# A change to a kernel

A Trainium2 kernel in raw Bass for eight cores. Each change is traced through the code before it is run; then its result is given, and at the end why.

## The inputs

From the reference program:

~~~python
kernel_name = 'mk_seq_postln_d1_jaxref_1024_b21275'
def setup_inputs(seed: int = 0):
    np.random.seed(seed)
    _w = jnp.asarray
    def _L0_attn_setup():
        import jax, jax.numpy as jnp
        import numpy as np
        B, S, D, K = (4, 4096, 1024, 64)
        key = jax.random.key(seed)
        kx, kq, kk, kv, ko = jax.random.split(key, 5)
        scale = 1.0 / np.sqrt(D)
        return {'x': jax.random.normal(kx, (B, S, D), dtype=jnp.float32), 'Wq': jax.random.uniform(kq, (K, D), dtype=jnp.float32, minval=-scale, maxval=scale), 'Wk': jax.random.uniform(kk, (K, D), dtype=jnp.float32, minval=-scale, maxval=scale), 'Wv': jax.random.uniform(kv, (K, D), dtype=jnp.float32, minval=-scale, maxval=scale), 'Wo': jax.random.uniform(ko, (D, K), dtype=jnp.float32, minval=-1.0 / np.sqrt(K), maxval=1.0 / np.sqrt(K))}
    _L0_attn_in = _L0_attn_setup()
    def _L0_ffn_setup():
        import jax, jax.numpy as jnp
        import numpy as np
        B, S, H, E, K, F = (4, 2048, 1024, 8, 512, 4096)
        key = jax.random.key(seed)
        k0, k1, k2, k3 = jax.random.split(key, 4)
        sc = lambda d: 1.0 / np.sqrt(d).astype(np.float32)
        return {'x': jax.random.normal(k0, (B, S, H), jnp.float32), 'Wg': jax.random.normal(k1, (E, H), jnp.float32) * sc(H), 'W1': jax.random.normal(k2, (E, H, F), jnp.float32) * sc(H), 'b1': jnp.zeros((E, F), jnp.float32), 'W2': jax.random.normal(k3, (E, F, H), jnp.float32) * sc(F), 'b2': jnp.zeros((E, H), jnp.float32)}
    _L0_ffn_in = _L0_ffn_setup()
    _d = {
        "L0_attn_x": _L0_attn_in["x"],
        "L0_attn_Wq": _L0_attn_in["Wq"],
        "L0_attn_Wk": _L0_attn_in["Wk"],
        "L0_attn_Wv": _L0_attn_in["Wv"],
        "L0_attn_Wo": _L0_attn_in["Wo"],
        "L0_ffn_Wg": _L0_ffn_in["Wg"],
        "L0_ffn_W1": _L0_ffn_in["W1"],
        "L0_ffn_b1": _L0_ffn_in["b1"],
        "L0_ffn_W2": _L0_ffn_in["W2"],
        "L0_ffn_b2": _L0_ffn_in["b2"],
    }
    _x0 = _d["L0_attn_x"]
    _d["L0_attn_x"] = jax.random.normal(jax.random.fold_in(jax.random.key(seed), 1), (8, 2048, 1024), dtype=_x0.dtype)
    del _x0
    return _d
~~~

## The kernel

This version passes the check below. Parts that the changes do not touch are left out, as marked.

~~~python
import numpy as np
import ml_dtypes
import concourse.bass as bass
import concourse.mybir as mybir
from concourse.bass_utils import run_bass_kernel_spmd
from contextlib import ExitStack
F32 = mybir.dt.float32
BF16 = mybir.dt.bfloat16
I32 = mybir.dt.int32
AF = mybir.ActivationFunctionType
ALU = mybir.AluOpType
IOA = bass.IndirectOffsetOnAxis
AX = mybir.AxisListType.X
S = 2048
D = 1024
HT = 8
E = 8
F = 4096
FT = 32
QD = 64
KSEL = 512
NCH = S // 128
NG = 4
NS = KSEL // 128
EPS = 1e-5
# ... lines 26 to 31 left out
AM_OFF = [0, 512, 896, 1152]
# ... lines 33 to 42 left out
def build_program():
    nc = bass.Bass("TRN2", target_bir_lowering=False)
    def din(name, shape, dt=F32):
        return nc.dram_tensor(name, shape, dt, kind="ExternalInput").ap()
    x_d = din("x", [S, D])
    xT_d = din("xT", [NG, 128, HT * 512])
    wkvq_d = din("wkvq", [128, HT * 192])
    woN_d = din("woN", [128, HT * QD])
    woT_d = din("woT", [QD, D])
    wg_d = din("wg", [128, HT * 32])
    w1_d = din("w1", [E, 8, 128, 4096])
    w2_d = din("w2", [E, 2, 4, 128, 4096])
# ... lines 55 to 61 stand in the diff
    x1bf = nc.dram_tensor("x1bf", [S, D], BF16, kind="Internal").ap()
    with ExitStack() as st_:
        def sb(name, shape, dt=F32):
            return st_.enter_context(nc.sbuf_tensor(name, shape, dt))
        def sem(name):
            return st_.enter_context(nc.semaphore(name))
        big0 = sb("big0", [128, FT * 512], BF16)
        ring = sb("ring", [128, RING, 4096], BF16)
        exT2 = [sb(f"exT{i}", [128, HT * KSEL], BF16) for i in range(2)]
# ... lines 71 to 75 left out
        slot = [ring[:, i, :].rearrange("p (j f) -> p j f", j=HT) for i in range(RING)]
        xTf = [big0[:, 8192 * i:8192 * (i + 1)].bitcast(F32).rearrange(
            "p (k t) -> p k t", k=HT) for i in range(2)]
        xTb = [exT2[i][:].rearrange("p (k t) -> p k t", k=HT) for i in range(2)]
        def two_slots(i):
            return ring[:, i:i + 2, :].rearrange("p s f -> p (s f)").bitcast(F32)
        xn = [outsb[:]] + [two_slots(i).rearrange("p (c d) -> p c d", d=D)
# ... lines 83 to 85 left out
        xsel = [t.bitcast(F32).rearrange("p (c d) -> p c d", d=D)
                for t in (exg[:].rearrange("p s d -> p (s d)"), exT2[0][:])]
        pre_f = two_slots(6)
# ... lines 89 to 95 stand in the diff
        Qb = [pre_b[0:QD, 2048 + 512 * i:2560 + 512 * i] for i in range(2)]
        woT_b = pre_b[0:QD, 3072:4096]
        pick_f = pick_a[:].rearrange("p c t -> p (c t)").bitcast(F32)
        exp_k = pick_f[0:QD, 0:512]
        exp_q = pick_f[0:QD, 512:1024]
        pre_g = two_slots(4)
        num_f = pre_g[0:QD + 1, 0:512]
        wg_f = pre_g[:, 512:768].rearrange("p (k e) -> p k e", k=HT)
        wg_c = pre_g[:, 768:1024].rearrange("p (k e) -> p k e", k=HT)
        mean_w = pre_g[:, 1024:1152]
        pre_h = pre_g[:, 1152:2560].bitcast(BF16)
        amb = pre_h[:, 0:1280]
        num_b = pre_h[0:QD, 1280:1792]
        kvt = pre_h[:, 1792:2312].rearrange("p (c m) -> p c m", c=4)
        sq_scr = sb("sq_scr", [128, D], BF16)
        state_f = sb("state_f", [QD, QD + 1])
        kv_b = sb("kv_b", [QD, QD + 1], BF16)
        wg_s = sb("wg_s", [128, 32])
        wg_m = sb("wg_m", [128, 32])
        gw_e = sb("gw_e", [QD + 1, 9])
# ... lines 116 to 119 left out
        rden = sb("rden", [128, NCH])
# ... lines 121 to 127 left out
        sums = sb("sums", [128, NCH, 2])
        ssq = sb("ssq", [128, NCH])
        mean1 = sb("mean1", [128, NCH])
        msq1 = sb("msq1", [128, NCH])
        var1 = sb("var1", [128, NCH])
        ln1 = sb("ln1", [128, NCH])
        rstd1 = sb("rstd1", [128, NCH])
# ... lines 135 to 155 left out
        gsum = sb("gsum", [128, NS])
        G2 = [sb(f"G{i}", [128, NS]) for i in range(2)]
        idx2 = [sb(f"idx{i}", [128, NS], I32) for i in range(2)]
# ... lines 159 to 165 stand in the diff
        same = cb[:, 640:768]
# ... lines 167 to 176 stand in the diff
        rstd2 = sb("rstd2", [128, NCH])
        shift2 = sb("shift2", [128, NCH])
        fin = e_sb[:].rearrange("p c e -> p (c e)")
        fin_st = fin[:, 0:48].rearrange("p (s v) -> p s v", s=NS)
        fin_mv = fin[:, 48:56].rearrange("p (s v) -> p s v", s=NS)
        fin_ln = fin[:, 56:60]
        fin_rstd = fin[:, 60:64]
        fin_shift = fin[:, 64:68]
# ... lines 185 to 200 stand in the diff
        s_woTb = sem("s_woTb")
        s_wgs = sem("s_wgs")
        s_wgm = sem("s_wgm")
        s_wgc = sem("s_wgc")
# ... lines 205 to 210 stand in the diff
        s_exp = sem("s_exp")
        s_vb = sem("s_vb")
        s_part = sem("s_part")
        s_feat = sem("s_feat")
        s_kvt = sem("s_kvt")
        s_kvts = sem("s_kvts")
        s_am = sem("s_am")
        s_amb = sem("s_amb")
        s_num = sem("s_num")
        s_numf = sem("s_numf")
        s_numb = sem("s_numb")
        s_st = sem("s_st")
        s_kvs = sem("s_kvs")
        s_gd = sem("s_gd")
        s_lgx = sem("s_lgx")
        s_del = sem("s_del")
        s_x1p = sem("s_x1p")
        s_sq = sem("s_sq")
        s_var = sem("s_var")
        s_ln = sem("s_ln")
        s_rstd = sem("s_rstd")
# ... lines 232 to 274 left out
        def _(sync):
            def load_xT(g):
                if g >= 2:
                    sync.wait_ge(s_gx, g - 1)
                sync.dma_start(out=xTf[g % 2].rearrange("p k t -> p (k t)"),
                               in_=xT_d[g]).then_inc(s_xT[g], 16)
            def load_xn(g):
                sync.dma_start(
# ... lines 283 to 291 stand in the diff
            load_xT(3)
            load_xn(2)
            load_xn(3)
            for g in range(NG):
                sync.wait_ge(s_norm, 4 * (g + 1))
                sync.dma_start(
                    out=x1acc[512 * g:512 * (g + 1), :].rearrange("(c p) d -> p c d", p=128),
                    in_=xn[g]).then_inc(s_x1st, 16)
# ... lines 300 to 311 left out
        def _(gpsimd):
            def wload(gi):
                e, k = divmod(gi, NPC)
                if gi >= RING:
                    gpsimd.wait_ge(s_tffn, piece_done(gi - RING))
                src = w1_d[e, k] if k < 8 else w2_d[e, (k - 8) // 4, (k - 8) % 4]
                gpsimd.dma_start(out=ring[:, gi % RING, :],
                                 in_=src).then_inc(s_wld[gi % RING], 16)
# ... lines 320 to 333 left out
            def scatter_adds(e):
# ... lines 335 to 337 left out
                for sN in range(NS):
                    gpsimd.indirect_dma_start(
                        x1acc, IOA(idx2[e % 2][:, sN:sN + 1], 0),
                        outsb[:, sN, :], None,
                        compute_op=ALU.add,
                    ).then_inc(s_gsc, 16)
            gpsimd.wait_ge(s_woT, 16)
# ... lines 345 to 351 stand in the diff
                                         rstd1[:, c:c + 1], nmr1[:, c:c + 1],
                                         ALU.mult, ALU.add).then_inc(s_norm, 1)
                gpsimd.wait_ge(s_norm, 4 * (g + 1))
# ... lines 355 to 365 stand in the diff
            wload(7)
            gpsimd.wait_ge(s_x1st, 16 * NG)
            for gi in range(8, RING):
                wload(gi)
            for gi in range(RING, E * NPC):
                e, k = divmod(gi - RING, NPC)
                wload(gi)
# ... lines 373 to 391 left out
                    outsb[:, sN, :], None,
                ).then_inc(s_fout, 16)
# ... lines 394 to 463 stand in the diff
                    tensor.matmul(bank[5][0:QD + 1, :], kv_b[:], Qb[g % 2],
                                  start=True, stop=False)
                tensor.wait_ge(s_kvts, g + 1)
                tensor.wait_ge(s_amb, 4 * g + 4)
                for j in range(4):
                    n = 128 * (4 - j)
                    mm = tensor.matmul(bank[5][0:QD + 1, 128 * j:512], kvt[:, j, 64:129],
                                       amb[:, AM_OFF[j]:AM_OFF[j] + n],
# ... lines 472 to 500 stand in the diff
            for r in range(ROUNDS):
                tensor.wait_ge(s_cnt, r + 1)
# ... lines 503 to 509 left out
            tensor.transpose(bank[2][:, 0:128], slot_t, identf).then_inc(s_slotT, 1)
            def t_dispatch(e):
                tensor.wait_ge(s_pick, e + 1)
                for c in range(NCH):
                    mm = tensor.matmul(ps_gd, pick_a[:, c, :],
                                       pay[:, c, :, :].rearrange("p s v -> p (s v)"),
                                       start=(c == 0), stop=(c == NCH - 1))
                mm.then_inc(s_disp, 1)
            def t_exT(e, sN):
# ... lines 519 to 525 left out
                mm.then_inc(s_ext, 1)
# ... lines 527 to 529 left out
            for e in range(E):
# ... lines 531 to 533 left out
                for g8 in range(8):
# ... lines 535 to 538 left out
                    for jj in range(4):
# ... lines 540 to 549 left out
                        mm.then_inc(s_tffn, 1)
# ... lines 551 to 553 left out
                for hh in range(2):
                    for q in range(4):
# ... lines 556 to 559 left out
                        for i in range(NS):
# ... lines 561 to 565 left out
                            for f in range(8):
                                mm = tensor.matmul(PS4[sN][:],
# ... lines 568 to 570 left out
                            if q == 3:
                                mm = tensor.matmul(PS4[sN][:], ones_b[:],
                                                   b2bf2[e % 2][0:1, 512 * hh:512 * (hh + 1)],
                                                   start=False, stop=True)
                                mm.then_inc(s_tffn, 1)
                        if q < 3:
                            mm.then_inc(s_tffn, 1)
# ... lines 578 to 580 left out
        def _(vector):
            vcnt = [0]
            def vg(ins):
# ... lines 584 to 594 stand in the diff
                    vector.wait_ge(s_am, 4 * g)
                vector.scalar_tensor_tensor(KVb[0:QD, :], exp_k, 1.0, bank[0][0:QD, :],
                                            ALU.min, ALU.max).then_inc(s_feat, 1)
                vector.wait_ge(s_exp, 2 * g + 2)
                vector.scalar_tensor_tensor(Qb[g % 2], exp_q, 1.0, bank[1][0:QD, :],
                                            ALU.min, ALU.max).then_inc(s_feat, 1)
            def stats_a(g):
                cs = slice(4 * g, 4 * g + 4)
                vg(vector.tensor_tensor(mean1[:, cs], sums[:, cs, 0], sums[:, cs, 1], ALU.add))
                vg(vector.tensor_scalar_mul(mean1[:, cs], mean1[:, cs], 1.0 / D))
                vg(vector.tensor_tensor(msq1[:, cs], mean1[:, cs], mean1[:, cs], ALU.mult))
                vector.wait_ge(s_sq, 4 * g + 4)
                vector.scalar_tensor_tensor(var1[:, cs], ssq[:, cs], 1.0 / D, msq1[:, cs],
                                            ALU.mult, ALU.subtract).then_inc(s_var, 1)
            def stats_b(g):
                cs = slice(4 * g, 4 * g + 4)
                vector.wait_ge(s_rstd, g + 1)
                vector.scalar_tensor_tensor(nmr1[:, cs], mean1[:, cs], -1.0, rstd1[:, cs],
                                            ALU.mult, ALU.mult).then_inc(s_nmr, 1)
                vg(vector.tensor_tensor(
                    lg[:, cs, :], lgx[:, cs, :],
                    rstd1[:, cs].unsqueeze(2).broadcast_to((128, 4, E)), ALU.mult))
                vg(vector.reduce_max(lmax[:, cs].unsqueeze(2), lg[:, cs, :], AX))
                vector.tensor_tensor(
                    lg[:, cs, :], lg[:, cs, :],
                    lmax[:, cs].unsqueeze(2).broadcast_to((128, 4, E)),
                    ALU.subtract).then_inc(s_lgm, 1)
            def stats_c(g):
                cs = slice(4 * g, 4 * g + 4)
                vector.wait_ge(s_esm, g + 1)
                vg(vector.reduce_sum(esum[:, cs].unsqueeze(2), e_sb[:, cs, :], AX))
                vg(vector.reciprocal(erec[:, cs], esum[:, cs]))
                vector.tensor_tensor(
                    sm_sb[:, cs, :], e_sb[:, cs, :],
                    erec[:, cs].unsqueeze(2).broadcast_to((128, 4, E)),
                    ALU.mult).then_inc(s_sm, 1)
            vector.memset(one_row[:], 1.0)
            vector.memset(ones_b[:], 1.0)
            vector.memset(kbias[:, 0:QD], 1.0)
            vector.memset(kbias[:, QD:128], 0.0)
            vector.memset(kvt[:, :, 128:129], 1.0)
            vector.memset(mean_w, 1.0 / D)
            vg(vector.memset(gw_e[:], 0.0))
            vector.memset(gw_e[QD:QD + 1, 8:9], 1.0)
# ... lines 639 to 679 stand in the diff
                vg(vector.tensor_tensor(
                    gdr[:, cs, :], gd_ps[:, :, 0:E],
# ... lines 682 to 711 stand in the diff
                vg(vector.tensor_tensor(cand[:], thr[:].bitcast(I32).broadcast_to((128, 8)),
                                        step_s[:, r, :], ALU.bitwise_or))
                with nc.allow_low_precision(reason="counts up to 128 are exact in bf16"):
                    for k in range(1, 8):
                        ins = vector.tensor_scalar(ge[:, k - 1, :], prob,
                                                   cand[:, k:k + 1].bitcast(F32), None,
                                                   ALU.is_ge, ALU.add,
                                                   accum_out=cnt[:, k:k + 1])
                ins.then_inc(s_cnt, 1)
                vector.wait_ge(s_sum, r + 1)
                vg(vector.scalar_tensor_tensor(kept[:], bank[3][:, 0:8], float(KSEL),
                                               cand[:].bitcast(F32),
                                               ALU.is_ge, ALU.mult))
                vg(vector.reduce_max(thr[:], kept[:], AX))
            with nc.allow_low_precision(reason="counts up to 128 are exact in bf16"):
                vector.tensor_scalar(gt, prob, thr[:], None, ALU.is_gt, ALU.add,
                                     accum_out=tot[:, 0:1])
                vector.tensor_scalar(eq, prob, thr[:], None, ALU.is_equal, ALU.add,
                                     accum_out=tot[:, 1:2]).then_inc(s_tot, 1)
# ... lines 731 to 742 left out
            vector.scalar_tensor_tensor(slot_t, gt, 4096.0, eq,
                                        ALU.add, ALU.add).then_inc(s_slot, 1)
# ... lines 745 to 755 left out
            def picks(e):
# ... lines 757 to 773 left out
                vector.tensor_tensor(
# ... lines 775 to 777 left out
                    ALU.mult).then_inc(s_pick, 1)
            def slots_of(e):
# ... lines 780 to 783 left out
                vector.scalar_tensor_tensor(idx2[e % 2][:], dg[:, :, 1], 128.0,
                                            dg[:, :, 0], ALU.mult,
                                            ALU.add).then_inc(s_idx, 1)
# ... lines 787 to 790 left out
            for e in range(E - 1):
                picks(e + 1)
                slots_of(e + 1)
                for hh in range(2):
                    for i in range(NS):
# ... lines 796 to 799 left out
                        vector.tensor_scalar(outsb[:, sN, 512 * hh:512 * (hh + 1)],
                                             PS4[sN][:], G2[e % 2][:, sN:sN + 1],
                                             None, ALU.mult).then_inc(s_vffn, 1)
# ... lines 803 to 807 left out
            def shift_of(c):
                vector.wait_ge(s_rstd2, c + 1)
                vector.scalar_tensor_tensor(shift2[:, c:c + 1], mv[:, c, 0:1], -1.0,
                                            rstd2[:, c:c + 1], ALU.mult,
                                            ALU.mult).then_inc(s_shift2, 1)
            def last_half(hh, i):
# ... lines 814 to 817 left out
                vector.scalar_tensor_tensor(outsb[:, sN, hs], PS4[sN][:],
                                            G2[e % 2][:, sN:sN + 1],
                                            xsel[sN // 2][:, sN % 2, hs],
                                            ALU.mult, ALU.add).then_inc(s_vffn, 1)
# ... lines 822 to 840 left out
            for i in range(NS):
# ... lines 842 to 845 left out
                vector.scalar_tensor_tensor(fin_shift[:, sN:sN + 1], fin_mv[:, sN, 0:1], -1.0,
                                            fin_rstd[:, sN:sN + 1], ALU.mult,
# ... lines 848 to 865 stand in the diff
                scalar.activation(exp_k, bank[0][0:QD, :], AF.Exp,
                                  bias=C_NEG).then_inc(s_exp, 1)
                if g > 0:
# ... lines 869 to 874 stand in the diff
            def parts(g):
# ... lines 876 to 918 stand in the diff
                    scalar.wait_ge(s_ext, NS * e + sN + 1)
                    scalar.activation(
                        exT2[e % 2][:].rearrange("p (k s) -> p k s", k=HT)[
                            :, :, 128 * sN:128 * (sN + 1)],
# ... lines 923 to 929 stand in the diff
                    scalar.activation(h1T(kk), bank[kk % 2][:], AF.Gelu_apprx_tanh,
                                      bias=b1f[:, e, kk:kk + 1]).then_inc(s_affn, 1)
                if e + 1 < E:
                    a_exT(e + 1)
            def rstd_of(c):
                scalar.wait_ge(s_var2, c + 1)
                scalar.activation(lnv[:, c:c + 1], mv[:, c, 1:2], AF.Ln,
                                  bias=C_EPS).then_inc(s_ln2, 1)
                scalar.wait_ge(s_ln2, c + 1)
                scalar.activation(rstd2[:, c:c + 1], lnv[:, c:c + 1], AF.Exp,
                                  scale=-0.5).then_inc(s_rstd2, 1)
            rstd_of(0)
            for c in range(NCH):
# ... lines 943 to 945 left out
                scalar.activation(x2[:, c, :], x2[:, c, :], AF.Identity,
                                  bias=shift2[:, c:c + 1],
                                  scale=rstd2[:, c:c + 1]).then_inc(s_norm2, 1)
            def fin_rstd_of(i):
                sN = S_ORDER[1][i]
                scalar.wait_ge(s_fvar, i + 1)
                scalar.activation(fin_ln[:, sN:sN + 1], fin_mv[:, sN, 1:2], AF.Ln,
                                  bias=C_EPS).then_inc(s_fln, 1)
                scalar.wait_ge(s_fln, i + 1)
                scalar.activation(fin_rstd[:, sN:sN + 1], fin_ln[:, sN:sN + 1], AF.Exp,
                                  scale=-0.5).then_inc(s_frstd, 1)
            for i in range(NS):
# ... lines 958 to 960 left out
                scalar.activation(outsb[:, sN, :], outsb[:, sN, :], AF.Identity,
                                  bias=fin_shift[:, sN:sN + 1],
                                  scale=fin_rstd[:, sN:sN + 1]).then_inc(s_fnorm, 1)
    return nc
def _consts():
    i = np.arange(128)
    bf = ml_dtypes.bfloat16
    triu = (i[:, None] <= i[None, :]).astype(np.float32)
    cmask = np.concatenate([triu, np.ones((128, 384), np.float32)], axis=1)
    same = i[:, None] % E == i[None, :] % E
    before = same & (i[:, None] // E < i[None, :] // E)
    t = i[:, None] + 128 * np.arange(NCH)[None, :]
# ... lines 973 to 981 stand in the diff
def _rows_by_tile(w):
    n, m = w.shape
    return np.ascontiguousarray(
        w.reshape(n // 128, 128, m).transpose(1, 0, 2)).reshape(128, -1)
def _w1_tiles(w1):
    w = np.asarray(w1).reshape(E, 8, 128, 8, 512)
    return np.ascontiguousarray(w.transpose(0, 3, 2, 1, 4)).reshape(E, 8, 128, 4096)
def _w2_tiles(w2):
    w = np.asarray(w2).reshape(E, 4, 8, 128, 2, 512)
    return np.ascontiguousarray(w.transpose(0, 4, 1, 3, 2, 5)).reshape(E, 2, 4, 128, 4096)
def kernel(L0_attn_x, L0_attn_Wq, L0_attn_Wk, L0_attn_Wv, L0_attn_Wo,
           L0_ffn_Wg, L0_ffn_W1, L0_ffn_b1, L0_ffn_W2, L0_ffn_b2):
    x = np.asarray(L0_attn_x)
# ... lines 995 to 1018 left out
~~~

## The check

Each version is built for the chip and then run in the instruction-level simulator with its race detector on. The run must end, and the outputs must be finite and agree with the reference within bounds. A version can fail by a data race, a semaphore race, a deadlock, NaN or inf, wrong values, a read of memory that it has not written, or a refusal by the build. The simulator fills memory that was never written with NaN and refuses most reads of bytes that still belong to an earlier tile. The race detector takes semaphore waits and drains, with what follows from them, as order. Queue order serves between TensorE's matmuls and transposes, except in the row-tile case below; on another engine it does not order a compute instruction's write after an earlier compute instruction's read, whatever the distance. It also counts as data races, when nothing orders them, two engines on one PSUM bank and 32-partition quadrant, reads included; two matmuls from different row tiles of one tiling mode into one bank and quadrant; and two Pool instructions in which different Q7 cores both read or both write the same 16 partitions, the cores being counted from each operand's start partition. A wait on an engine's compute instruction covers its earlier compute instructions. Most reads of SBUF or PSUM bytes last written under another tensor's name are refused, padding included.

## Change 1, to the kernel above

~~~diff
--- before.py
+++ after.py
@@ -55,7 +55,7 @@
     b1_d = din("b1", [128, E * FT])
     b2_d = din("b2", [E, D])
     cb_d = din("cb", [128, 1060], BF16)
-    cf_d = din("cf", [128, 138])
+    cf_d = din("cf", [128, 128])
     step_d = din("step", [128, ROUNDS * 8], I32)
     out_d = nc.dram_tensor("out", [S, D], F32, kind="ExternalOutput").ap()
     x1acc = nc.dram_tensor("x1acc", [S, D], F32, kind="Internal").ap()
@@ -89,7 +89,7 @@
         wkvq_f = pre_f[:, 0:1536]
         woT_f = pre_f[0:QD, 1536:2560]
         woN_f = pre_f[:, 2560:3072].rearrange("p (k m) -> p k m", k=HT)
-        part = [pre_f[:, 3072 + 512 * i:3584 + 512 * i] for i in range(2)]
+        part = [pre_f[:, 3072 + 128 * i:3200 + 128 * i] for i in range(2)]
         pre_b = exg[:].rearrange("p s d -> p (s d)")
         wkvq_b = pre_b[:, 0:1536].rearrange("p (k m) -> p k m", k=HT)
         KVb = pre_b[:, 1536:2048]
@@ -159,7 +159,8 @@
         b1f = sb("b1f", [128, E, FT])
         b2bf2 = [sb(f"b2bf{i}", [1, D], BF16) for i in range(2)]
         cb = sb("cb_s", [128, 1060], BF16)
-        cf = sb("cf_s", [128, 138])
+        cf = sb("cf_s", [128, 128])
+        cns = sb("cns", [128, 2])
         step_s = sb("step_s", [128, ROUNDS, 8], I32)
         identb = cb[:, 0:128]
         cmask = cb[:, 128:640]
@@ -167,10 +168,9 @@
         before = cb[:, 768:896]
         ids_sb = cb[:, 896:928].rearrange("p (c t) -> p c t", t=2)
         iota_s = cb[:, 928:1060]
-        identf = cf[:, 0:128]
-        sel32 = cf[:, 128:136]
-        C_EPS = cf[:, 136:137]
-        C_NEG = cf[0:QD, 137:138]
+        identf = cf[:]
+        C_EPS = cns[:, 0:1]
+        C_NEG = cns[0:QD, 1:2]
         half_st = sb("half_st", [128, NCH, 12])
         mv = sb("mv", [128, NCH, 2])
         lnv = sb("lnv", [128, NCH])
@@ -185,16 +185,26 @@
         bank = [st_.enter_context(nc.psum_tensor(f"bank{i}", [128, 512], F32))
                 for i in range(8)]
         kvt_ps = bank[7][:, 0:256].bitcast(BF16)
-        gd_ps = bank[7][:, 256:292].rearrange("p (c e) -> p c e", e=9)
-        xg_ps = bank[7][:, 320:352].rearrange("p (c e) -> p c e", e=E)
+        am_ps = [bank[3][:, 0:512], bank[4][:, 0:384], bank[7][:, 256:512], bank[4][:, 384:512]]
+        gx_ps = bank[2][:, 0:128]
+        st_ps = bank[2][0:QD, 128:128 + QD + 1]
+        xt_ps = bank[2][:, 256:384]
+        xg_ps = xt_ps.rearrange("p (c m) -> p c m", m=32)[:, :, 0:E]
+        gd_ps = bank[2][:, 384:420].rearrange("p (c e) -> p c e", e=9)
+        gw_ps = bank[2][0:QD, 420:428]
+        wm_ps = bank[2][:, 428:460]
         ps_gd = bank[4][:, 0:5 * NS]
         ps_ex = [bank[5][:].bitcast(BF16), bank[6][:].bitcast(BF16)]
         PS4 = [bank[2], bank[3], bank[0], bank[1]]
         s_wkvq = sem("s_wkvq")
         s_xT = [sem(f"s_xT{g}") for g in range(NG)]
+        s_xTh = sem("s_xTh")
+        s_wg = sem("s_wg")
+        s_woN = sem("s_woN")
+        s_step = sem("s_step")
+        s_b1 = sem("s_b1")
         s_xn = [sem(f"s_xn{g}") for g in range(NG)]
         s_cst = sem("s_cst")
-        s_wsm = sem("s_wsm")
         s_woT = sem("s_woT")
         s_init = sem("s_init")
         s_wb = sem("s_wb")
@@ -205,6 +215,7 @@
         s_gw = sem("s_gw")
         s_gwe = sem("s_gwe")
         s_xTb = sem("s_xTb")
+        s_xTc = sem("s_xTc")
         s_kv = sem("s_kv")
         s_q = sem("s_q")
         s_gx = sem("s_gx")
@@ -283,9 +294,19 @@
                     out=xn[g],
                     in_=x_d[512 * g:512 * (g + 1), :].rearrange("(c p) d -> p c d", p=128),
                 ).then_inc(s_xn[g], 16)
+            sync.dma_start(out=wg_f.rearrange("p k e -> p (k e)"),
+                           in_=wg_d).then_inc(s_wg, 16)
             sync.dma_start(out=wkvq_f, in_=wkvq_d).then_inc(s_wkvq, 16)
-            load_xT(0)
+            for h, s_half in ((0, s_xT[0]), (1, s_xTh)):
+                sync.dma_start(
+                    out=xTf[0][:, 4 * h:4 * h + 4, :].rearrange("p k t -> p (k t)"),
+                    in_=xT_d[0, :, 2048 * h:2048 * (h + 1)]).then_inc(s_half, 16)
+            sync.dma_start(out=cb[:], in_=cb_d).then_inc(s_cst, 16)
+            sync.dma_start(out=woN_f.rearrange("p k m -> p (k m)"),
+                           in_=woN_d).then_inc(s_woN, 16)
             load_xT(1)
+            sync.dma_start(out=woT_f, in_=woT_d).then_inc(s_woT, 16)
+            sync.dma_start(out=cf[:], in_=cf_d).then_inc(s_cst, 16)
             load_xn(0)
             load_xT(2)
             load_xn(1)
@@ -345,7 +366,14 @@
             gpsimd.tensor_copy(woT_b, woT_f).then_inc(s_woTb, 1)
             b2load(0)
             b2load(1)
-            for g in range(NG):
+            def cast_hi(g):
+                gpsimd.wait_ge(s_xT[g], 16)
+                gpsimd.wait_ge(s_xTc, g)
+                if g >= 2:
+                    gpsimd.wait_ge(s_q, g - 1)
+                gpsimd.tensor_copy(xTb[g % 2][:, 4:8, :],
+                                   xTf[g % 2][:, 4:8, :]).then_inc(s_xTc, 1)
+            def norm(g):
                 gpsimd.wait_ge(s_nmr, g + 1)
                 for c in range(4 * g, 4 * g + 4):
                     gpsimd.tensor_scalar(xn[g][:, c % 4, :], xn[g][:, c % 4, :],
@@ -355,11 +383,20 @@
                 gpsimd.dma_start(
                     out=x1bf[512 * g:512 * (g + 1), :].rearrange("(c p) d -> p c d", p=128),
                     in_=xn[g]).then_inc(s_x1b, 16)
-                if g == 1:
-                    gpsimd.wait_ge(s_xn[3], 16)
-                if g >= 1:
-                    wload(2 * g - 2)
-                    wload(2 * g - 1)
+            cast_hi(1)
+            cast_hi(2)
+            norm(0)
+            cast_hi(3)
+            norm(1)
+            gpsimd.wait_ge(s_xn[3], 16)
+            wload(0)
+            wload(1)
+            norm(2)
+            wload(2)
+            wload(3)
+            norm(3)
+            wload(4)
+            wload(5)
             gpsimd.wait_ge(s_x1b, 16 * NG)
             gathers(0)
             wload(6)
@@ -394,70 +431,57 @@
             gpsimd.wait_ge(s_fout, 16 * NS)
         @block.tensor
         def _(tensor):
-            def t_kvq(g):
-                xb = xTb[g % 2]
-                tensor.wait_ge(s_xTb, g + 1)
-                if g > 0:
-                    tensor.wait_ge(s_feat, 2 * g - 1)
-                    tensor.wait_ge(s_vb, g)
+            def mm_kv(g, lo, hi):
+                for kt in range(lo, hi):
+                    mm = tensor.matmul(bank[0][:], wkvq_b[:, kt, 0:128], xTb[g % 2][:, kt, :],
+                                       start=False, stop=(kt == HT - 1))
+                return mm
+            def mm_q(g, lo, hi):
+                for kt in range(lo, hi):
+                    mm = tensor.matmul(bank[1][0:QD, :], wkvq_b[:, kt, 128:192],
+                                       xTb[g % 2][:, kt, :],
+                                       start=False, stop=(kt == HT - 1))
+                return mm
+            def bias_kv():
                 tensor.matmul(bank[0][:], kbias[:], one_row[:], start=True, stop=False)
-                for kt in range(HT):
-                    mm = tensor.matmul(bank[0][:], wkvq_b[:, kt, 0:128], xb[:, kt, :],
-                                       start=False, stop=(kt == HT - 1))
-                mm.then_inc(s_kv, 1)
-                if g > 0:
-                    tensor.wait_ge(s_feat, 2 * g)
+            def bias_q():
                 tensor.matmul(bank[1][0:QD, :], ones_b[0:1, 0:QD], one_row[:],
                               start=True, stop=False)
-                for kt in range(HT):
-                    mm = tensor.matmul(bank[1][0:QD, :], wkvq_b[:, kt, 128:192], xb[:, kt, :],
-                                       start=False, stop=(kt == HT - 1))
-                mm.then_inc(s_q, 1)
+            def t_kv(g):
+                tensor.wait_ge(s_feat, 2 * g - 1)
+                tensor.wait_ge(s_vb, g)
+                if g >= 2:
+                    tensor.wait_ge(s_x1p, 4 * (g - 2) + 1)
+                bias_kv()
+                tensor.wait_ge(s_xTb, g + 1)
+                mm_kv(g, 0, 4)
+                tensor.wait_ge(s_xTc, g + 1)
+                mm_kv(g, 4, HT).then_inc(s_kv, 1)
+            def t_q(g):
+                tensor.wait_ge(s_feat, 2 * g)
+                bias_q()
+                mm_q(g, 0, HT).then_inc(s_q, 1)
             def t_gate(g):
                 if g > 0:
                     tensor.wait_ge(s_part, g)
                 for kt in range(HT):
-                    r = 32 * (kt % 4)
-                    mm = tensor.matmul(bank[2][r:r + 32, :], wg_c[:, kt, :],
-                                       xTf[g % 2][:, kt, :],
-                                       start=(kt < 4), stop=(kt >= 4))
+                    for c in range(4):
+                        mm = tensor.matmul(gx_ps[32 * c:32 * (c + 1), :], wg_c[:, kt, :],
+                                           xTf[g % 2][:, kt, 128 * c:128 * (c + 1)],
+                                           start=(kt == 0), stop=(kt == HT - 1))
                 mm.then_inc(s_gx, 1)
-            tensor.wait_ge(s_init, 1)
-            tensor.wait_ge(s_wb, 1)
-            t_kvq(0)
-            tensor.wait_ge(s_wgs, 1)
-            tensor.matmul(bank[7][:, 0:32], mean_w, wg_s[:],
-                          start=True, stop=True).then_inc(s_wgm, 1)
-            tensor.wait_ge(s_wgc, 1)
-            for kt in range(HT):
-                mm = tensor.matmul(bank[7][0:QD, 64:72], woN_f[:, kt, :], wg_c[:, kt, 0:E],
-                                   start=(kt == 0), stop=(kt == HT - 1))
-            mm.then_inc(s_gw, 1)
-            t_gate(0)
-            for g in range(NG):
+            def t_am(g):
                 tensor.wait_ge(s_feat, 2 * g + 2)
                 tensor.wait_ge(s_vb, g + 1)
-                if g > 0:
-                    tensor.wait_ge(s_lgx, g)
-                else:
-                    tensor.wait_ge(s_gwe, 1)
-                    tensor.wait_ge(s_cst, 48)
                 for c in range(4):
                     mm = tensor.transpose(kvt_ps[:, 128 * c:128 * (c + 1)],
                                           KVb[:, 128 * c:128 * (c + 1)], identb)
                 mm.then_inc(s_kvt, 1)
-                if g > 0:
-                    tensor.wait_ge(s_x1p, 4 * g - 1)
                 for j in range(4):
-                    n = 128 * (4 - j)
-                    if j >= 2:
-                        tensor.wait_ge(s_amb, 4 * g + j - 1)
-                    tensor.matmul(bank[3 + j % 2][:, 0:n], KVb[0:QD, 128 * j:128 * (j + 1)],
+                    tensor.matmul(am_ps[j], KVb[0:QD, 128 * j:128 * (j + 1)],
                                   Qb[g % 2][:, 128 * j:512],
                                   start=True, stop=True).then_inc(s_am, 1)
-                if g + 1 < NG:
-                    t_kvq(g + 1)
-                    t_gate(g + 1)
+            def t_num(g):
                 if g > 0:
                     tensor.wait_ge(s_x1p, 4 * g)
                     tensor.wait_ge(s_kvs, g)
@@ -472,29 +496,71 @@
                                        start=(g == 0 and j == 0), stop=(j == 3))
                 mm.then_inc(s_num, 1)
                 for c in range(4):
-                    mm = tensor.matmul(bank[7][0:QD, 0:QD + 1], kvt[:, c, 0:QD],
+                    mm = tensor.matmul(st_ps, kvt[:, c, 0:QD],
                                        kvt[:, c, 64:129], start=(c == 0), stop=(c == 3))
                 mm.then_inc(s_st, 1)
-                tensor.wait_ge(s_kvs, g + 1)
+            def t_gd(g):
+                if g > 0:
+                    tensor.wait_ge(s_lgx, g)
+                tensor.wait_ge(s_part, g + 1)
+                tensor.transpose(xt_ps, part[g % 2], identf)
                 tensor.wait_ge(s_numf, g + 1)
-                tensor.wait_ge(s_part, g + 1)
                 for c in range(4):
-                    tensor.matmul(gd_ps[:, c, :], num_f[:, 128 * c:128 * (c + 1)], gw_e[:],
-                                  start=True, stop=True)
-                    mm = tensor.matmul(xg_ps[:, c, :], part[g % 2][:, 128 * c:128 * (c + 1)],
-                                       sel32, start=True, stop=True)
+                    mm = tensor.matmul(gd_ps[:, c, :], num_f[:, 128 * c:128 * (c + 1)], gw_e[:],
+                                       start=True, stop=True)
                 mm.then_inc(s_gd, 1)
+            def t_delta(g, c, b):
+                tensor.matmul(bank[b][:], num_b[:, 128 * c:128 * (c + 1)],
+                              woT_b[:, 0:512], start=True, stop=True)
+                tensor.matmul(bank[b + 1][:], num_b[:, 128 * c:128 * (c + 1)],
+                              woT_b[:, 512:1024], start=True, stop=True).then_inc(s_del, 1)
+            tensor.wait_ge(s_init, 1)
+            tensor.wait_ge(s_wgs, 1)
+            tensor.matmul(wm_ps, mean_w, wg_s[:], start=True, stop=True).then_inc(s_wgm, 1)
+            tensor.wait_ge(s_wb, 1)
+            bias_kv()
+            bias_q()
+            tensor.wait_ge(s_xTb, 1)
+            mm_kv(0, 0, 4)
+            mm_q(0, 0, 4)
+            tensor.wait_ge(s_xTc, 1)
+            mm_kv(0, 4, HT).then_inc(s_kv, 1)
+            mm_q(0, 4, HT).then_inc(s_q, 1)
+            tensor.wait_ge(s_wgc, 1)
+            t_gate(0)
+            tensor.wait_ge(s_woN, 16)
+            for kt in range(HT):
+                mm = tensor.matmul(gw_ps, woN_f[:, kt, :], wg_c[:, kt, 0:E],
+                                   start=(kt == 0), stop=(kt == HT - 1))
+            mm.then_inc(s_gw, 1)
+            tensor.wait_ge(s_cst, 32)
+            t_am(0)
+            t_kv(1)
+            t_q(1)
+            t_gate(1)
+            tensor.wait_ge(s_gwe, 1)
+            tensor.wait_ge(s_woTb, 1)
+            for g in range(NG):
+                t_num(g)
+                t_gd(g)
+                if g + 1 < NG:
+                    t_am(g + 1)
                 tensor.wait_ge(s_numb, g + 1)
-                if g == 0:
-                    tensor.wait_ge(s_woTb, 1)
-                for c in range(4):
-                    if c >= 2:
-                        tensor.wait_ge(s_x1p, 4 * g + c - 1)
-                    b = 3 if c % 2 == 0 else 5
-                    tensor.matmul(bank[b][:], num_b[:, 128 * c:128 * (c + 1)],
-                                  woT_b[:, 0:512], start=True, stop=True)
-                    tensor.matmul(bank[b + 1][:], num_b[:, 128 * c:128 * (c + 1)],
-                                  woT_b[:, 512:1024], start=True, stop=True).then_inc(s_del, 1)
+                t_delta(g, 0, 0)
+                t_delta(g, 1, 5)
+                if g + 2 < NG:
+                    t_kv(g + 2)
+                    tensor.wait_ge(s_x1p, 4 * g + 2)
+                    t_delta(g, 2, 5)
+                    t_q(g + 2)
+                    tensor.wait_ge(s_x1p, 4 * g + 3)
+                    t_delta(g, 3, 5)
+                    t_gate(g + 2)
+                else:
+                    tensor.wait_ge(s_x1p, 4 * g + 1)
+                    t_delta(g, 2, 0)
+                    tensor.wait_ge(s_x1p, 4 * g + 2)
+                    t_delta(g, 3, 5)
             tensor.wait_ge(s_sm, NG)
             tensor.transpose(bank[2][:, 0:128], sm_sb[:].rearrange("p c e -> p (c e)"),
                              identf).then_inc(s_probT, 1)
@@ -584,11 +650,12 @@
                 ins.then_inc(s_vself, 1)
                 vcnt[0] += 1
                 vector.wait_ge(s_vself, vcnt[0])
-            def cast_xT(g):
+            def cast_lo(g):
                 vector.wait_ge(s_xT[g], 16)
                 if g >= 2:
                     vector.wait_ge(s_q, g - 1)
-                vector.tensor_copy(xTb[g % 2], xTf[g % 2]).then_inc(s_xTb, 1)
+                vector.tensor_copy(xTb[g % 2][:, 0:4, :],
+                                   xTf[g % 2][:, 0:4, :]).then_inc(s_xTb, 1)
             def feats(g):
                 vector.wait_ge(s_exp, 2 * g + 1)
                 if g > 0:
@@ -639,41 +706,60 @@
             vector.memset(cnt[:, 0:1], float(KSEL // NCH))
             vector.memset(thr[:], 0.0)
             vector.memset(zero[:], 0.0)
+            vector.memset(cns[:, 0:1], EPS)
+            vector.memset(cns[:, 1:2], -1.0)
             vector.memset(state_f[:], 0.0).then_inc(s_init, 1)
-            vector.wait_ge(s_wkvq, 16)
-            vector.tensor_copy(wkvq_b.rearrange("p k m -> p (k m)"), wkvq_f).then_inc(s_wb, 1)
-            cast_xT(0)
-            vector.wait_ge(s_wsm, 48)
-            vector.reduce_sum(wg_s[:].unsqueeze(2), wg_f.rearrange("p k e -> p e k"),
-                              AX).then_inc(s_wgs, 1)
-            vector.wait_ge(s_wgm, 1)
-            vg(vector.tensor_copy(wg_m[:], bank[7][:, 0:32]))
-            vector.tensor_tensor(wg_c, wg_f,
-                                 wg_m[:].unsqueeze(1).broadcast_to((128, HT, 32)),
-                                 ALU.subtract).then_inc(s_wgc, 1)
-            feats(0)
-            vector.wait_ge(s_gw, 1)
-            vector.tensor_copy(gw_e[0:QD, 0:E], bank[7][0:QD, 64:72]).then_inc(s_gwe, 1)
-            cast_xT(1)
-            vector.wait_ge(s_cst, 48)
-            for g in range(NG):
-                cs = slice(4 * g, 4 * g + 4)
+            def masks(g):
                 for j in range(4):
                     n = 128 * (4 - j)
                     vector.wait_ge(s_am, 4 * g + j + 1)
                     vector.tensor_tensor(amb[:, AM_OFF[j]:AM_OFF[j] + n],
-                                         bank[3 + j % 2][:, 0:n], cmask[:, 0:n],
+                                         am_ps[j], cmask[:, 0:n],
                                          ALU.mult).then_inc(s_amb, 1)
+            def x_plus_attn(g, c, b):
+                cc = 4 * g + c
+                vector.wait_ge(s_del, cc + 1)
+                vector.scalar_tensor_tensor(
+                    xn[g][:, c, 0:512], bank[b][:], rden[:, cc:cc + 1],
+                    xn[g][:, c, 0:512], ALU.mult, ALU.add,
+                    accum_out=sums[:, cc, 0:1])
+                vector.scalar_tensor_tensor(
+                    xn[g][:, c, 512:1024], bank[b + 1][:], rden[:, cc:cc + 1],
+                    xn[g][:, c, 512:1024], ALU.mult, ALU.add,
+                    accum_out=sums[:, cc, 1:2]).then_inc(s_x1p, 1)
+            vector.wait_ge(s_wg, 16)
+            vector.reduce_sum(wg_s[:].unsqueeze(2), wg_f.rearrange("p k e -> p e k"),
+                              AX).then_inc(s_wgs, 1)
+            vector.wait_ge(s_wgm, 1)
+            vg(vector.tensor_copy(wg_m[:], wm_ps))
+            vector.tensor_tensor(wg_c, wg_f,
+                                 wg_m[:].unsqueeze(1).broadcast_to((128, HT, 32)),
+                                 ALU.subtract).then_inc(s_wgc, 1)
+            vector.wait_ge(s_wkvq, 16)
+            vector.tensor_copy(wkvq_b.rearrange("p k m -> p (k m)"), wkvq_f).then_inc(s_wb, 1)
+            cast_lo(0)
+            vector.wait_ge(s_xTh, 16)
+            vector.tensor_copy(xTb[0][:, 4:8, :], xTf[0][:, 4:8, :]).then_inc(s_xTc, 1)
+            feats(0)
+            vector.wait_ge(s_gw, 1)
+            vector.tensor_copy(gw_e[0:QD, 0:E], gw_ps).then_inc(s_gwe, 1)
+            vector.wait_ge(s_cst, 32)
+            cast_lo(1)
+            masks(0)
+            for g in range(NG):
+                cs = slice(4 * g, 4 * g + 4)
+                if g + 1 < NG:
+                    feats(g + 1)
+                if g > 0:
+                    vector.wait_ge(s_x1p, 4 * g)
+                    stats_a(g - 1)
+                vector.wait_ge(s_num, g + 1)
+                vector.tensor_copy(num_b, bank[5][0:QD, :]).then_inc(s_numb, 1)
+                vector.wait_ge(s_st, g + 1)
+                vg(vector.tensor_tensor(state_f[:], state_f[:], st_ps, ALU.add))
+                vector.tensor_copy(kv_b[:], state_f[:]).then_inc(s_kvs, 1)
                 if g > 0:
                     stats_b(g - 1)
-                if g + 1 < NG:
-                    feats(g + 1)
-                vector.wait_ge(s_numf, g + 1)
-                vector.tensor_copy(num_b, num_f[0:QD, :]).then_inc(s_numb, 1)
-                vector.wait_ge(s_st, g + 1)
-                vg(vector.tensor_tensor(state_f[:], state_f[:], bank[7][0:QD, 0:QD + 1],
-                                        ALU.add))
-                vector.tensor_copy(kv_b[:], state_f[:]).then_inc(s_kvs, 1)
                 vector.wait_ge(s_gd, g + 1)
                 vg(vector.tensor_scalar_add(deneps[:, cs].unsqueeze(2), gd_ps[:, :, 8:9], 1e-6))
                 vg(vector.reciprocal(rden[:, cs], deneps[:, cs]))
@@ -682,30 +768,25 @@
                     rden[:, cs].unsqueeze(2).broadcast_to((128, 4, E)), ALU.mult))
                 vector.tensor_tensor(lgx[:, cs, :], gdr[:, cs, :], xg_ps,
                                      ALU.add).then_inc(s_lgx, 1)
+                if g + 2 < NG:
+                    cast_lo(g + 2)
                 vector.wait_ge(s_xn[g], 16)
-                for c in range(4):
-                    cc = 4 * g + c
-                    b = 3 if c % 2 == 0 else 5
-                    vector.wait_ge(s_del, cc + 1)
-                    vector.scalar_tensor_tensor(
-                        xn[g][:, c, 0:512], bank[b][:], rden[:, cc:cc + 1],
-                        xn[g][:, c, 0:512], ALU.mult, ALU.add,
-                        accum_out=sums[:, cc, 0:1])
-                    vector.scalar_tensor_tensor(
-                        xn[g][:, c, 512:1024], bank[b + 1][:], rden[:, cc:cc + 1],
-                        xn[g][:, c, 512:1024], ALU.mult, ALU.add,
-                        accum_out=sums[:, cc, 1:2]).then_inc(s_x1p, 1)
-                if g + 2 < NG:
-                    cast_xT(g + 2)
+                x_plus_attn(g, 0, 0)
+                x_plus_attn(g, 1, 5)
+                if g + 1 < NG:
+                    masks(g + 1)
+                x_plus_attn(g, 2, 5 if g + 2 < NG else 0)
+                x_plus_attn(g, 3, 5)
                 if g > 0:
                     stats_c(g - 1)
-                vector.wait_ge(s_x1p, 4 * g + 4)
-                stats_a(g)
+            vector.wait_ge(s_x1p, 4 * NG)
+            stats_a(NG - 1)
             stats_b(NG - 1)
             stats_c(NG - 1)
             vector.wait_ge(s_sm, NG)
             vg(vector.tensor_copy(gsplit[:, :, :, 0], sm_sb[:]))
             vg(vector.tensor_tensor(gres, sm_sb[:], gsplit[:, :, :, 0], ALU.subtract))
+            vector.wait_ge(s_step, 16)
             vector.wait_ge(s_probT, 1)
             vg(vector.tensor_copy(prob, bank[2][:, 0:128]))
             for r in range(ROUNDS):
@@ -848,18 +929,11 @@
                                             ALU.mult).then_inc(s_fshift, 1)
         @block.scalar
         def _(scalar):
-            scalar.dma_start(out=wg_f.rearrange("p k e -> p (k e)"),
-                             in_=wg_d).then_inc(s_wsm, 16)
-            scalar.dma_start(out=cf[:], in_=cf_d).then_inc(s_cst, 16)
-            scalar.dma_start(out=woN_f.rearrange("p k m -> p (k m)"),
-                             in_=woN_d).then_inc(s_wsm, 16)
-            scalar.dma_start(out=cb[:], in_=cb_d).then_inc(s_cst, 16)
-            scalar.dma_start(out=woT_f, in_=woT_d).then_inc(s_woT, 16)
             scalar.dma_start(out=step_s[:].rearrange("p r k -> p (r k)"),
-                             in_=step_d).then_inc(s_cst, 16)
+                             in_=step_d).then_inc(s_step, 16)
             scalar.dma_start(out=b1f[:].rearrange("p e f -> p (e f)"),
-                             in_=b1_d).then_inc(s_wsm, 16)
-            def exps(g):
+                             in_=b1_d).then_inc(s_b1, 16)
+            def exp_kv(g):
                 scalar.wait_ge(s_kv, g + 1)
                 if g > 0:
                     scalar.wait_ge(s_feat, 2 * g)
@@ -869,6 +943,7 @@
                     scalar.wait_ge(s_am, 4 * g)
                 scalar.activation(KVb[QD:128, :], bank[0][QD:128, :],
                                   AF.Copy).then_inc(s_vb, 1)
+            def exp_of_q(g):
                 scalar.wait_ge(s_q, g + 1)
                 scalar.activation(exp_q, bank[1][0:QD, :], AF.Exp,
                                   bias=C_NEG).then_inc(s_exp, 1)
@@ -876,43 +951,62 @@
                 scalar.wait_ge(s_gx, g + 1)
                 if g >= 2:
                     scalar.wait_ge(s_gd, g - 1)
-                scalar.activation(part[g % 2], bank[2][:], AF.Copy).then_inc(s_part, 1)
+                scalar.activation(part[g % 2], gx_ps, AF.Copy).then_inc(s_part, 1)
+            def squares(g, c):
+                cc = 4 * g + c
+                scalar.wait_ge(s_x1p, cc + 1)
+                if cc > 0:
+                    scalar.wait_ge(s_sq, cc)
+                scalar.activation(sq_scr[:], xn[g][:, c, :], AF.Square,
+                                  accum_out=ssq[:, cc:cc + 1]).then_inc(s_sq, 1)
+            def rstd_of_x1(g):
+                cs = slice(4 * g, 4 * g + 4)
+                scalar.wait_ge(s_var, g + 1)
+                scalar.activation(ln1[:, cs], var1[:, cs], AF.Ln,
+                                  bias=C_EPS).then_inc(s_ln, 1)
+                scalar.wait_ge(s_ln, g + 1)
+                scalar.activation(rstd1[:, cs], ln1[:, cs], AF.Exp,
+                                  scale=-0.5).then_inc(s_rstd, 1)
             def e_soft(g):
                 cs = slice(4 * g, 4 * g + 4)
                 scalar.wait_ge(s_lgm, g + 1)
                 scalar.activation(e_sb[:, cs, :], lg[:, cs, :], AF.Exp).then_inc(s_esm, 1)
-            scalar.wait_ge(s_cst, 48)
-            exps(0)
+            scalar.wait_ge(s_init, 1)
+            exp_kv(0)
+            exp_of_q(0)
             parts(0)
             for g in range(NG):
-                cs = slice(4 * g, 4 * g + 4)
                 scalar.wait_ge(s_kvt, g + 1)
                 if g > 0:
                     scalar.wait_ge(s_st, g)
                 scalar.activation(kvt[:, :, 0:128],
                                   kvt_ps.rearrange("p (c m) -> p c m", c=4),
                                   AF.Copy).then_inc(s_kvts, 1)
-                if g + 1 < NG:
-                    exps(g + 1)
+                if g == 0:
+                    exp_kv(1)
+                    exp_of_q(1)
+                    parts(1)
+                else:
+                    squares(g - 1, 0)
+                    squares(g - 1, 1)
+                    if g + 1 < NG:
+                        exp_kv(g + 1)
+                    squares(g - 1, 2)
+                    if g + 1 < NG:
+                        exp_of_q(g + 1)
+                    squares(g - 1, 3)
+                    if g + 1 < NG:
+                        parts(g + 1)
                 scalar.wait_ge(s_num, g + 1)
                 scalar.activation(num_f, bank[5][0:QD + 1, :], AF.Copy).then_inc(s_numf, 1)
-                if g + 1 < NG:
-                    parts(g + 1)
                 if g > 0:
-                    e_soft(g - 1)
-                for c in range(4):
-                    cc = 4 * g + c
-                    scalar.wait_ge(s_x1p, cc + 1)
-                    if cc > 0:
-                        scalar.wait_ge(s_sq, cc)
-                    scalar.activation(sq_scr[:], xn[g][:, c, :], AF.Square,
-                                      accum_out=ssq[:, cc:cc + 1]).then_inc(s_sq, 1)
-                scalar.wait_ge(s_var, g + 1)
-                scalar.activation(ln1[:, cs], var1[:, cs], AF.Ln,
-                                  bias=C_EPS).then_inc(s_ln, 1)
-                scalar.wait_ge(s_ln, g + 1)
-                scalar.activation(rstd1[:, cs], ln1[:, cs], AF.Exp,
-                                  scale=-0.5).then_inc(s_rstd, 1)
+                    rstd_of_x1(g - 1)
+                if g > 1:
+                    e_soft(g - 2)
+            e_soft(NG - 2)
+            for c in range(4):
+                squares(NG - 1, c)
+            rstd_of_x1(NG - 1)
             e_soft(NG - 1)
             def a_exT(e):
                 for sN in range(NS):
@@ -923,7 +1017,7 @@
                         ps_ex[sN % 2].rearrange("p (k s) -> p k s", k=HT),
                         AF.Copy).then_inc(s_exe, 1)
             a_exT(0)
-            scalar.wait_ge(s_wsm, 48)
+            scalar.wait_ge(s_b1, 16)
             for e in range(E):
                 for kk in range(FT):
                     scalar.wait_ge(s_tffn, e * T_FFN + kk + 1)
@@ -973,9 +1067,7 @@
     ids = np.stack([t % 128, t // 128], axis=-1).reshape(128, NCH * 2)
     iota = np.tile(np.concatenate([i, np.arange(NS)])[None, :], (128, 1))
     cb = np.concatenate([np.eye(128), cmask, same, before, ids, iota], axis=1).astype(bf)
-    sel32 = (i[:, None] % 32 == np.arange(E)[None, :]).astype(np.float32)
-    cf = np.concatenate([np.eye(128), sel32, np.full((128, 1), EPS), np.full((128, 1), -1.0)],
-                        axis=1).astype(np.float32)
+    cf = np.eye(128).astype(np.float32)
     step = np.arange(8)[None, :] << (27 - 3 * np.arange(ROUNDS))[:, None]
     step = np.tile(step.reshape(1, 8 * ROUNDS), (128, 1)).astype(np.int32)
     return dict(cb=cb, cf=cf, step=step)
~~~

### Trace

1. Hunks in order.
- `cf_d` shrinks to [128, 128] (`sel32` and constants removed).
- `part[i]` shrinks to 128 columns of `pre_f`.
- `cf` is identity only; a new `cns` [128, 2] holds EPS and -1.
- PSUM views: `am_ps` over banks 3, 4, 7, 4; `gx_ps`, `st_ps`, `xt_ps`, `gd_ps`, `gw_ps`, `wm_ps` all in bank 2; `kvt_ps` stays in bank 7.
- New semaphores `s_xTh`, `s_wg`, `s_woN`, `s_step`, `s_b1`, `s_xTc`; `s_wsm` removed.
- Sync takes most loads; xT[0] comes in two halves.
- GpSimd: `cast_hi` for the upper four k tiles, and norms and wloads unrolled.
- Tensor: phases split and reordered, `t_am` one group ahead, `t_delta` on banks 0/1 and 5/6.
- Vector: `cast_lo`, `masks`, `x_plus_attn`, reordered startup and loop.
- Scalar: `exps` split, `squares` delayed by a group, and constants taken from `cns`.
- `_consts`: `cf` becomes the identity.

2. Constants. Does anything read `cns` before it is written? `vector.memset(cns[:, 0:1], EPS)` and the -1.0 memset precede `vector.memset(state_f[:], 0.0).then_inc(s_init, 1)`. Scalar starts with `scalar.wait_ge(s_init, 1)`, which covers the earlier Vector instructions. `cf` is 128 columns in the host array, in DRAM and in SBUF. This closes.

3. Load semaphores. `s_cst` now receives 16 from `cb` and 16 from `cf`. Tensor and Vector both wait for 32, which needs both to be complete. `s_wg`, `s_woN`, `s_step` and `s_b1` each serve one DMA. `s_xT[0]` serves the first half of xT[0] and `s_xTh` the second. `t_gate(0)` reads all of `xTf[0]`; Tensor has by then waited `s_xTb` 1 and `s_xTc` 1, and Vector gives the latter after `vector.wait_ge(s_xTh, 16)`. This closes.

4. Is `s_xTc`, incremented by Vector and GpSimd, a semaphore race? GpSimd's first increment follows `gpsimd.wait_ge(s_xTc, g)` with g=1, so value 1 is Vector's alone. `cast_hi(2)` waits 2 and `cast_hi(3)` waits 3. The increments form one chain. This closes.

5. Reuse of xT buffers. `load_xT(2)` waits `s_gx` 1, from `t_gate(0)`, and Tensor waited on both casts before that gate. `cast_hi(2)` and `cast_lo(2)` wait `s_q` 1, after the last reads of `xTb[0]`. Groups 1 and 3 repeat this with `s_gx` 2 and `s_q` 2. This closes.

6. Does the new order deadlock? Tensor at g=0: `t_num(0)` needs `s_kvts` 1 and `s_amb` 4; `masks(0)` precedes Vector's loop and waits only on `t_am(0)`. `t_gd(0)` needs `s_numf` 1 and `s_part` 1; Scalar passes `exp_kv(1)`, `exp_of_q(1)` and `parts(1)`, all fed by Tensor's prologue. `t_am(1)` needs `s_feat` 4, from `feats(1)` at the top of Vector's loop. `t_kv(2)` needs `s_x1p` 1, given after `cast_lo(2)`, and `s_xTc` 3, given before `norm(0)` blocks GpSimd.
At g=1 `feats(2)` needs `exp_kv(2)`, which follows `squares(0, 1)`, already fed by g=0. `stats_b(0)` needs `rstd_of_x1(0)`, after `num_f` of group 1, which `t_num(1)` feeds. `norm(0)` then frees `cast_hi(3)` for `t_kv(3)`. At g=3 nothing is prefetched and each wait is met from earlier work. No cycle appears in the printed lines.

7. Feature buffers. `feats(2)` rewrites `Qb[0]` after `s_am` 8. `feats(3)` rewrites `Qb[1]`, read by `t_num(1)`, and Vector waited `s_num` 2 at g=1. `exp_kv(g)` waits `s_feat` 2g before overwriting `exp_k`, and the V copy waits `s_am` 4g. This closes.

8. Banks 0 and 1 under deltas. `t_delta(0, 0, 0)` overwrites the kv and q results of group 1. `s_numb` 1 comes from Vector after `feats(1)`; `s_numf` 1 comes from Scalar after `exp_kv(1)` and `exp_of_q(1)`. Both readers are finished. `t_kv(2)` waits `s_x1p` 1, and `t_q(2)` follows it on the same queue, so bank 1 is released too. This closes.

9. Bank 4. `am_ps[1]` is `bank[4][:, 0:384]` and `am_ps[3]` is `bank[4][:, 384:512]`. In `t_am(0)` the four matmuls issue with no wait between them, incrementing `s_am` to 1, 2, 3, 4. In `masks(0)` the trip j=1 waits `s_am` >= 2 and then reads bank 4, all 128 partitions. Could Tensor's j=3 write run at that moment?
The removed code had `tensor.wait_ge(s_amb, 4 * g + j - 1)` for j >= 2; the new `t_am` has no `s_amb` wait. Vector does not wait for `s_am` 4 until j=3. No chain orders the read of columns 0:384 against the write of 384:512. The columns are disjoint, but the Trainium skill's PSUM page says two engines on one bank and quadrant collide even at disjoint columns. The check counts that as a data race.

10. Bank 7. `kvt_ps` is columns 0:256 in F32 terms and `am_ps[2]` is columns 256:512. `t_am(0)` writes the four transposes and increments `s_kvt`, then issues the scores. Scalar does `scalar.wait_ge(s_kvt, g + 1)` and reads all of `kvt_ps`. Is Tensor's j=2 write ordered after that read? `s_kvts` is awaited only in `t_num`, after `t_am`. Hence the write of `am_ps[2]` and Scalar's read share bank 7 and all quadrants with no order. Vector's mask read for j=2, after `s_am` 3, is likewise unordered with Scalar's read. The same holds for every group.

11. Bank 2, earlier still. `t_gate(0)` ends with `mm.then_inc(s_gx, 1)`, and `parts(0)` reads `gx_ps`, bank 2 columns 0:128, partitions 0 to 127. Tensor next waits `s_woN` 16, a DMA semaphore, then writes `gw_ps`, bank 2 columns 420:428, partitions 0 to 63. It does not wait for `s_part` 1 before this; that wait first comes in `t_gate(1)`. The read and the write share quadrants 0 and 1 with no order between them.
Also, Vector copies `gw_ps` after `s_gw`, behind `feats(0)`. Tensor's `t_gate(1)` writes bank 2 and waits `s_part` 1 and, through `t_q(1)`, `s_feat` 2, which precedes the copy. `s_gwe` is waited only after `t_gate(1)`. This is a second unordered pair in that bank.

12. Could those bank pairs be ordered by a hidden line? The Tensor, Scalar and Vector lines from prologue to group 0 are printed in the kernel or the diff, a few unchanged ones inside `feats` and `exp_kv` included. Those sit in the readers, and nothing there puts a wait into `t_am` or before the `gw_ps` matmuls. The finding stands.

13. Values. The gate transpose leaves expert e of token chunk c at column 32c+e, which the `xg_ps` view picks. `t_gate` gives each chunk its own quadrant, so each start flag clears only its own quadrant's bits, by the PSUM page. The arithmetic is consistent; wrong values are not the first fault expected.

14. Weighing. No unwritten read, illegal operand or deadlock was found. Unordered two-engine accesses exist in bank 2 (`parts(0)` against `gw_ps`), bank 7 (`kvt_ps` against `am_ps[2]`) and bank 4 (mask j=1 against score j=3). A detector that takes only waits and drains, with what follows from them, as order between two engines likely meets bank 2 first. The forecast is a PSUM bank data race.

Verdict before the run: it fails with a data race (chance of passing: 5 in 100).

### Result

The version failed with a data race.

~~~text
PsumBankConflict: PSUM bank conflict (core 0): Activation READ(bank2) and the earlier PE WRITE(bank2) both use PSUM bank 2, partitions 0-31, and nothing orders them: the earlier instruction is PE instruction #59 and engine Activation is only synchronized with PE instructions through #51.
Prior Instruction I-670 :  PE Matmult out=[dt.float32@bank2_set+420:[[512, 64], [1, 8]]] in=[dt.float32@ring_set+9184:[[28672, 128], [1, 8]], dt.float32@ring_set+15296:[[28672, 128], [1, 64]]] start_tensor_calc=False stop_tensor_calc=True tile_size=(128, 64) tile_position=(0, 0)  update:S[s_gw]++1
Current Instruction I-6992 : ACT Activation out=[dt.float32@ring_set+15360:[[28672, 128], [1, 128]]] in=[dt.float32@bank2_set:[[512, 128], [1, 128]], 0, 1, 0] func=ActivationFunctionType.Copy  update:S[s_part]++1
~~~

## Trying a fix

Step 11: PE #59 is the last `gw_ps` matmul; Activation, `parts(0)`, is ordered only through PE #51. `s_part` must precede it. The repair also closes steps 9 and 10, other bank 2 pairs, Scalar and Vector reading bank 5 together, and `stats_c(0)` waiting behind `s_var` 2.

~~~diff
--- before.py
+++ after.py
@@ -479,4 +479,6 @@
                 mm.then_inc(s_kvt, 1)
                 for j in range(4):
+                    if j == 2:
+                        tensor.wait_ge(s_kvts, g + 1)
                     tensor.matmul(am_ps[j], KVb[0:QD, 128 * j:128 * (j + 1)],
                                   Qb[g % 2][:, 128 * j:512],
@@ -496,4 +498,5 @@
                                        start=(g == 0 and j == 0), stop=(j == 3))
                 mm.then_inc(s_num, 1)
+                tensor.wait_ge(s_part, min(g + 2, NG))
                 for c in range(4):
                     mm = tensor.matmul(st_ps, kvt[:, c, 0:QD],
@@ -504,4 +507,5 @@
                     tensor.wait_ge(s_lgx, g)
                 tensor.wait_ge(s_part, g + 1)
+                tensor.wait_ge(s_kvs, g + 1)
                 tensor.transpose(xt_ps, part[g % 2], identf)
                 tensor.wait_ge(s_numf, g + 1)
@@ -529,4 +533,5 @@
             tensor.wait_ge(s_wgc, 1)
             t_gate(0)
+            tensor.wait_ge(s_part, 1)
             tensor.wait_ge(s_woN, 16)
             for kt in range(HT):
@@ -538,6 +543,6 @@
             t_kv(1)
             t_q(1)
+            tensor.wait_ge(s_gwe, 1)
             t_gate(1)
-            tensor.wait_ge(s_gwe, 1)
             tensor.wait_ge(s_woTb, 1)
             for g in range(NG):
@@ -713,5 +718,5 @@
                 for j in range(4):
                     n = 128 * (4 - j)
-                    vector.wait_ge(s_am, 4 * g + j + 1)
+                    vector.wait_ge(s_am, 4 * g + 4)
                     vector.tensor_tensor(amb[:, AM_OFF[j]:AM_OFF[j] + n],
                                          am_ps[j], cmask[:, 0:n],
@@ -754,5 +759,5 @@
                     vector.wait_ge(s_x1p, 4 * g)
                     stats_a(g - 1)
-                vector.wait_ge(s_num, g + 1)
+                vector.wait_ge(s_numf, g + 1)
                 vector.tensor_copy(num_b, bank[5][0:QD, :]).then_inc(s_numb, 1)
                 vector.wait_ge(s_st, g + 1)
@@ -1000,8 +1005,8 @@
                 scalar.wait_ge(s_num, g + 1)
                 scalar.activation(num_f, bank[5][0:QD + 1, :], AF.Copy).then_inc(s_numf, 1)
+                if g > 1:
+                    e_soft(g - 2)
                 if g > 0:
                     rstd_of_x1(g - 1)
-                if g > 1:
-                    e_soft(g - 2)
             e_soft(NG - 2)
             for c in range(4):
~~~

Each bank 2 write now follows the last foreign read. `s_kvts` guards bank 7, all four scores precede the mask reads of bank 4, and `s_numf` puts Vector's bank 5 read after Scalar's. Waiting on `s_amb` inside `t_am` would deadlock, since `masks(g + 1)` follows `s_del`. Moving `e_soft(g - 2)` first breaks the cycle with `stats_c`. The new waits could close another cycle, but none is found; a race resting on left-out lines is the larger risk. Chance of passing: 82 in 100.

The patched version passed the check.

The run confirms that the reported pair is gone and that the version ends with good values; it was not run on a chip. The patch cures the fault by ordering the accesses. It gives up the overlap of the j=0 mask, bank 3, with the later scores. `gw_ps` could instead sit in bank 6, first used by `t_delta(0, 1, 5)`. No hunk was tested alone, so none is proven needed.

## Why change 1 failed

The check's rule decides the case, and the PSUM page of the Trainium skill agrees: two engines in one bank and quadrant collide even at disjoint columns. Before the change the gate scores had bank 2 and the `gw` product bank 7, so this pair shared no bank; `s_amb` waits before the scores j >= 2 and the wait for `s_kvs` at g + 1 guarded other shared banks.

On a chip, overlap would give `PSUM_COLLISION` and mostly wrong reads, by that page; whether the two overlap in time is not run.

The trace in hindsight. Step 11 decided it, and its first pair, `parts(0)` against the `gw_ps` matmuls, is the reported one. Step 9 names one further pair and step 10 two, none of which the message shows; the patched version orders all three with waits.

Step 11 is false at "This is a second unordered pair in that bank". Vector copies `gw_ps` before `cast_lo(1)`, which gives `s_xTb` 2, and `t_kv(1)` waits for `s_xTb` 2 before `t_gate(1)`. That wait covers Vector's earlier copy, so the patch did not need to move the `s_gwe` wait.

Step 6 is false at "No cycle appears in the printed lines", and step 14 repeats it. At g=1 Vector ends in `stats_c(0)`, which waits `s_esm` 1. Scalar gives that in `e_soft(0)` at g=2, after `rstd_of_x1(1)`, which waits `s_var` 2. Vector gives `s_var` 2 in `stats_a(1)` at g=2, behind `stats_c(0)`. This is a deadlock that the failing run did not reach; the patched version removes it by calling `e_soft(g - 2)` before `rstd_of_x1(g - 1)`.

Step 8 holds for banks 0 and 1, but the list in step 14 is incomplete. In bank 5 Vector's read into `num_b` and Scalar's read into `num_f` both wait for `s_num` and have no order between them. In bank 2 Vector reads `st_ps` after `s_st` while `t_gd` goes on to write `xt_ps` without a wait for `s_kvs` at g + 1. In the same bank `parts(1)` reads `gx_ps` while `t_num(0)` may write `st_ps`, and the next two groups repeat this. The patched version orders these pairs too.

Step 12 leaned on the unchanged lines of `feats` and `exp_kv` sitting only in the readers; the kernel and the diff print those lines, and they bear it out.

To carry over. When small PSUM results are packed into one bank, list each engine's reads and writes of that bank by quadrant and find the waits that order every cross-engine pair in one quadrant, whatever the columns, counting a wait on a later compute instruction of the same engine; then follow every wait across the loop trips for a cycle.
